# A change to a kernel

A Trainium2 kernel in raw Bass. Each change is traced through the code before it is run; then its result is given, and at the end why.

## The inputs

From the reference program:

~~~python
kernel_name = 'mk_gnn_resnorm_d1_gnn_r8_8547be'
_drawn_inputs = setup_inputs
def setup_inputs(seed: int=0):
    np.random.seed(seed)
    _w = jnp.asarray
    def _rec_inputs():
        import jax
        import jax.numpy as jnp
        _gk = jax.random.key(seed)
        x = -0.0001006 + 1 * jax.random.normal(jax.random.fold_in(_gk, 1), (12500, 96), jnp.float32)
        _s = jax.random.randint(jax.random.fold_in(_gk, 2), (200000,), 0, 12500, jnp.int32)
        _d = jax.random.randint(jax.random.fold_in(_gk, 3), (200000,), 0, 12500, jnp.int32)
        _loop = jnp.arange(12500, dtype=jnp.int32)
        src = jnp.concatenate([_s, _d, _loop])
        dst = jnp.concatenate([_d, _s, _loop])
        _o = jnp.argsort(dst, stable=True)
        src = src[_o]
        dst = dst[_o]
        edge_attr_96 = 5.93493e-05 + 1.00006 * jax.random.normal(jax.random.fold_in(_gk, 11), (412500, 96), jnp.float32)
        return (x, src, dst, edge_attr_96)
    x, src, dst, edge_attr_96 = _rec_inputs()
    def _L0_gnn_setup():
        import jax, jax.numpy as jnp
        import numpy as np
        N_NODES = 6250
        N_EDGES = 100000
        IN_DIM = 96
        NUM_HEADS = 8
        HEAD_DIM = IN_DIM // NUM_HEADS
        key = jax.random.key(seed)
        ks = jax.random.split(key, 11)
        s = 1.0 / np.sqrt(IN_DIM)
        return {'x': jax.random.normal(ks[0], (N_NODES, IN_DIM), dtype=jnp.float32), 'edge_index': jax.random.randint(ks[1], (2, N_EDGES), 0, N_NODES, dtype=jnp.int64), 'edge_attr': jax.random.normal(ks[2], (N_EDGES, IN_DIM), dtype=jnp.float32), 'Wq': jax.random.normal(ks[3], (IN_DIM, IN_DIM), dtype=jnp.float32) * s, 'bq': jax.random.normal(ks[4], (IN_DIM,), dtype=jnp.float32) * s, 'Wk': jax.random.normal(ks[5], (IN_DIM, IN_DIM), dtype=jnp.float32) * s, 'bk': jax.random.normal(ks[6], (IN_DIM,), dtype=jnp.float32) * s, 'We': jax.random.normal(ks[7], (IN_DIM, IN_DIM), dtype=jnp.float32) * s, 'be': jax.random.normal(ks[8], (IN_DIM,), dtype=jnp.float32) * s, 'Wv': jax.random.normal(ks[9], (IN_DIM, IN_DIM), dtype=jnp.float32) * s, 'bv': jax.random.normal(ks[10], (IN_DIM,), dtype=jnp.float32) * s}
    _L0_gnn_all = _L0_gnn_setup()
    _L0_gnn_in = {k: v for k, v in _L0_gnn_all.items() if k in ('Wq', 'bq', 'Wk', 'bk', 'We', 'be', 'Wv', 'bv')}
    del _L0_gnn_all
    return {'x': x, 'src': src, 'dst': dst, 'edge_attr_96': edge_attr_96, 'L0_gnn_Wq': _L0_gnn_in['Wq'], 'L0_gnn_bq': _L0_gnn_in['bq'], 'L0_gnn_Wk': _L0_gnn_in['Wk'], 'L0_gnn_bk': _L0_gnn_in['bk'], 'L0_gnn_We': _L0_gnn_in['We'], 'L0_gnn_be': _L0_gnn_in['be'], 'L0_gnn_Wv': _L0_gnn_in['Wv'], 'L0_gnn_bv': _L0_gnn_in['bv']}
def setup_inputs(seed=0):
    import zlib
    import numpy as np
    out = dict(_drawn_inputs(seed))
    spreads = {}
    factors = {}
    for name, (base, spread) in spreads.items():
        noise = np.random.default_rng([zlib.crc32(name.encode()), seed]).standard_normal(out[name].shape)
        drawn = base * np.exp(spread * noise) if base else spread * noise
        out[name] = jnp.asarray(drawn.astype(out[name].dtype))
    for name, factor in factors.items():
        out[name] = (out[name] * factor).astype(out[name].dtype)
    return out
~~~

## The kernel

This version passes the check below. Parts that the changes do not touch are left out, as marked.

~~~python
from contextlib import ExitStack
import concourse.bass as bass
from concourse import mybir
ALU = mybir.AluOpType
ACT = mybir.ActivationFunctionType
AX_X = mybir.AxisListType.X
F32 = mybir.dt.float32
BF16 = mybir.dt.bfloat16
I32 = mybir.dt.int32
I16 = mybir.dt.int16
P = 128
HEADS = 8
G = 4
CHUNK = P * G
WIN = 32
WIN_SHIFT = 5
PARTS = 3
SUM_LAG = 5
DEPTH = 4
MSG_RING = 8
OUT_RING = 8
TURN_DST = 9
SQ = 32
SEL = WIN * PARTS
SEL_READ = 106
SEL_LOAD = 102
RING = 8
HALF = RING // 2
EA_RING = 16
EA_GROUP = 4
EA_AHEAD = 16
IDX_RING = 16
IDX_GROUP = 4
IDX_AHEAD = 8
NP = 125
NP16 = 112
BATCH = 4
NOWHERE = -1.0e6
def at_least(engine, sem, value):
    if not (isinstance(value, int) and value <= 0):
        engine.wait_ge(sem, value)
def run_steps(engine, step, chunks, lag, round_values=None, lead=0, unroll=RING, ahead=0):
    rounds = (chunks - 1 - ahead) // unroll
    for s in range(-lead, unroll):
        step(s, s % unroll, None)
    with engine.Fori(1, rounds) as i:
        values = [None] * unroll if round_values is None else round_values(i)
        for u in range(unroll):
            step(i * unroll + u, u, values[u])
    for s in range(rounds * unroll, chunks + lag):
        step(s, s % unroll, None)
def run_batches(engine, step, batches, lag, shift=0, unroll=4):
    rounds = (batches - 1 - shift) // unroll
    for b in range(unroll + shift):
        step(b, b % unroll)
    with engine.Fori(1, rounds) as i:
        for u in range(unroll):
            step(i * unroll + u + shift, (u + shift) % unroll)
    for b in range(rounds * unroll + shift, batches + lag):
        step(b, b % unroll)
def gnn_kernel(nc, x, src, dst, edge_attr, Wq, bq, Wk, bk, We, be, Wv, bv, out):
    N, D = x.shape
    E = src.shape[0]
    HD = D // HEADS
    DA = D + 1
    DZ = D + HEADS
    C = (E + CHUNK - 1) // CHUNK
    FULL = E // CHUNK
    DUP = C * CHUNK - E
    NQ = 115
    NJ = FULL // NQ
    TILES = N // NP
    N_PAD = (N + WIN + P - 1) // P * P
    QSCALE = float(HD) ** -0.5
    EPS_LN = 1e-5
    assert NQ * NJ == FULL and FULL == C - 1 and NP * TILES == N
    BATCHES = TILES // BATCH
    assert TILES % BATCH == 0 and BATCHES % 4 == 1 and 1 << WIN_SHIFT == WIN
    assert N_PAD < 1 << 15 and SEL <= P
    assert G * D + WIN <= 512 and D % SQ == 0 and P % SQ == 0 and BATCH * max(DZ, NP) <= 512 and NQ * G <= 512 and BATCH % 2 == 0
    kv_dram = nc.dram_tensor("kv_table", (N, 2 * D), F32)
    q_dram = nc.dram_tensor("q_table", (N_PAD * PARTS, D), BF16)
    dst16_dram = nc.dram_tensor("dst_by_chunk", (C * CHUNK,), I16)
    base_dram = nc.dram_tensor("chunk_base", (C,), I32)
    extra_dram = nc.dram_tensor("chunk_extra_windows", (C,), I32)
    with ExitStack() as ctx:
        def sb(name, shape, dt=F32):
            return ctx.enter_context(nc.sbuf_tensor(name, shape, dt))
        def sem(name):
            return ctx.enter_context(nc.semaphore(name))
        iota_i = sb("iota_i", [P, P], I32)
        part_i = sb("part_i", [P, 1], I32)
        iota = sb("iota", [P, P])
# ... lines 94 to 104 left out
        ea = ea_mem[0:D, :].rearrange("p (c e) -> p c e", e=CHUNK)
# ... lines 106 to 110 left out
        msg = msg_mem[:, :].rearrange("p (c g f) -> p c g f", g=G, f=DZ)
# ... lines 112 to 131 left out
        rel = sb("rel", [P, C * G])
# ... lines 133 to 136 left out
        eaT = sb("eaT", [DA, DEPTH, CHUNK])
        away = sb("away", [SEL, 2, CHUNK], BF16)
        ohT = sb("ohT", [SEL, MSG_RING, CHUNK], BF16)
        oh = sb("oh", [P, DEPTH, G, WIN])
        kqe = sb("kqe", [P, G, D])
        raw_score = sb("raw_score", [P, G * HEADS])
        score = sb("score", [P, 2, G * HEADS])
# ... lines 144 to 147 left out
        x_res = spare[:, 0:4 * BATCH * D].rearrange("p (u j d) -> p u j d", j=BATCH, d=D)
        y = kv_mem[:, 0:OUT_RING * BATCH * D].rearrange("p (u j d) -> p u j d", j=BATCH, d=D)
        z_inv = sb("z_inv", [P, 2, BATCH, HEADS])
        y_stats = sb("y_stats", [P, 2, BATCH, 6])
        mean_var = sb("mean_var", [P, 2, BATCH, 2])
        eps = sb("eps", [P, 1])
        std = sb("std", [P, 2, BATCH])
        std_inv = sb("std_inv", [P, 2, BATCH])
        shift = sb("shift", [P, 2, BATCH])
        bank = [ctx.enter_context(nc.psum_tensor(f"bank{i}", [P, 512], F32)) for i in range(8)]
        e_ps = [bank[i][:, 0:G * D] for i in range(DEPTH)]
        sum_ps = [bank[i][0:DZ, G * D:G * D + WIN] for i in range(DEPTH)]
        q_ps = bank[DEPTH:2 * DEPTH]
        iota_made = sem("iota_made")
        ident_step = sem("ident_step")
        ident_ready = sem("ident_ready")
        ones_ready = sem("ones_ready")
        zero_set = sem("zero_set")
        w_kvq_in = sem("w_kvq_in")
        w_e_in = sem("w_e_in")
        dst_in = sem("dst_in")
        src_in = sem("src_in")
        src_end_in = sem("src_end_in")
        src_float = sem("src_float")
        src_turned = sem("src_turned")
# ... lines 173 to 209 left out
        pe_step = sem("pe_step")
        ea_turned = sem("ea_turned")
# ... lines 212 to 217 left out
        exp_done = sem("exp_done")
        msg_ready = sem("msg_ready")
# ... lines 220 to 261 left out
        NODE_PARTS = [(0, NP16), (NP16, NP)]
        def landed_half(engine, c, u):
            if isinstance(c, int):
                engine.wait_ge(dst_b_in[u // HALF], 16 * (c // RING + 1))
            else:
                engine.wait_ge(dst_b_in[u // HALF], (c - u) * (16 // RING) + 16)
        def landed(engine, sems, c, u, per_load):
            if isinstance(c, int):
                engine.wait_ge(sems[u], per_load * (c // RING + 1))
            else:
                engine.wait_ge(sems[u], (c - u) * (per_load // RING) + per_load)
        IN_TAB = "these tables hold a chunk's least destination and how many further windows it has"
        def load_bases(engine, first):
            return nc.values_load_multi_w_load_instructions(
                base_tab[0:1, bass.ds(first, RING)], engines=(engine.engine,), min_val=0, max_val=N - 1,
                skip_runtime_bounds_check_because=IN_TAB)[1]
        def taken(engine, sem, value=1):
            engine.wait_ge(sem, value)
            engine.sem_clear(sem)
        f_looked = sem("f_looked")
        def further_pass(engine, chunk, every=None):
            reach = engine.value_load(most[0:1, 0:1], min_val=0, max_val=N // WIN)
            with engine.If(reach > 0):
                with engine.Fori(0, C) as c:
                    if every is not None:
                        every(c)
                    extra = engine.value_load(extra_tab[0:1, bass.ds(c, 1)], min_val=0, max_val=N // WIN)
                    with engine.If(extra > 0):
                        chunk(c, extra)
                    engine.sem_inc(f_looked, 1)
        def wait_all(engine, sems):
            for u in range(4):
                engine.wait_ge(sems[u], 32 * ((BATCHES - u + 3) // 4))
        def wait_batch(engine, sems, b, u):
            ring = len(sems)
            engine.wait_ge(sems[u], 32 * (b // ring + 1) if isinstance(b, int) else (b - u) * (32 // ring) + 32)
        def within(node):
            return nc.s_assert_within(node, 0, N - 1, skip_runtime_bounds_check_because=
                                      "a chunk's windows end with the one that holds its greatest destination")
        def load_edges(engine, s, g):
            count = min(EA_GROUP, C - s) if isinstance(s, int) else EA_GROUP
            whole = count - 1 if isinstance(s, int) and s + count == C else count
            parts = [(s * CHUNK, g * EA_GROUP, whole)] + ([(E - CHUNK, g * EA_GROUP + whole, 1)] if whole < count else [])
            for edge, slot, chunks in parts:
                for k in range(0, D, SQ):
                    engine.dma_start(ea[k:k + SQ, slot:slot + chunks, :].rearrange("i c (b f) -> i (c b) f", f=SQ),
                                     edge_attr[bass.ds(edge, chunks * CHUNK), k:k + SQ].rearrange(
                                         "(b i) f -> i b f", i=SQ)).then_inc(ea_in[g], 16)
        def landed_edges(engine, c, u):
            if isinstance(c, int):
                last = c // EA_GROUP == (C - 1) // EA_GROUP
                engine.wait_ge(ea_in[u // EA_GROUP], 16 * (D // SQ) * (c // EA_RING + (2 if last else 1)))
            else:
                engine.wait_ge(ea_in[u // EA_GROUP], (c - u) * (16 * (D // SQ) // EA_RING) + 16 * (D // SQ))
        def load_destinations(engine, s, h):
            count = min(HALF, C - s) if isinstance(s, int) else HALF
            engine.dma_start(dst_b[:, h * HALF:h * HALF + count, :], dst16_dram[bass.ds(s * CHUNK, count * CHUNK)].rearrange(
                "(a c r) -> a c r", a=1, c=count).to_broadcast((SEL_LOAD, count, CHUNK))).then_inc(dst_b_in[h], 16)
        def load_x(engine, b, h):
            for lo, hi in NODE_PARTS:
                engine.dma_start(x_in[lo:hi, h, :, :], x_t[lo:hi, bass.ds(b * BATCH, BATCH), :]).then_inc(x_in_landed[h], 16)
# ... lines 323 to 325 left out
            def node_batch(b, u):
                if not isinstance(b, int) or 4 <= b < BATCHES:
                    sp.wait_ge(x_turned, b - 3)
                    load_x(sp, b, u)
                if not isinstance(b, int) or b >= 3:
                    m, um = b - 3, (u - 3) % 4
                    sp.wait_ge(kv_evac_act, m + 1)
                    sp.wait_ge(kv_evac_dve, m + 1)
                    for lo, hi in NODE_PARTS:
                        sp.dma_start(kv_t[lo:hi, bass.ds(m * BATCH, BATCH), :], kv_out[lo:hi, um, :, :]).then_inc(kv_stored[um], 16)
# ... lines 336 to 342 left out
            def load_queries(u, base):
                sp.dma_start(q_win[:, u, :], q_dram[bass.ds(base * PARTS, SEL_READ), :]).then_inc(q_win_in[u], 16)
            def half_round(s, h, bases):
                sp.wait_ge(pe_step, s - HALF)
                sp.sem_inc(loads_allowed, 1)
                for k in range(min(HALF, C - s) if isinstance(s, int) else HALF):
                    base = sp.value_load(base_tab[0:1, bass.ds(s + k, 1)], min_val=0, max_val=N - 1) if bases is None else bases[k]
                    load_queries(h * HALF + k, base)
# ... lines 351 to 356 left out
            def store_queries(b, u):
                sp.wait_ge(q_parts_ready, b + 1)
                for lo, hi in NODE_PARTS:
                    sp.dma_start(q_t[lo:hi, bass.ds(b * BATCH, BATCH), :, :], q_out[lo:hi, u, :, :, :]).then_inc(q_stored[u], 16)
# ... lines 361 to 377 left out
            def first_edge_of(c):
                return nc.s_assert_within(c * CHUNK - (c // (C - 1)) * DUP, 0, E - CHUNK,
                                          skip_runtime_bounds_check_because="c is below C")
            def further(c, extra):
                base = sp.value_load(base_tab[0:1, bass.ds(c, 1)], min_val=0, max_val=N - 1)
                first_edge = first_edge_of(c)
                for k in range(0, D, SQ):
                    sp.dma_start(ea[k:k + SQ, 0, :].rearrange("i (b f) -> i b f", f=SQ),
                                 edge_attr[bass.ds(first_edge, CHUNK), k:k + SQ].rearrange("(b i) f -> i b f", i=SQ)).then_inc(f_ea_in, 16)
                sp.dma_start(dst_b[0:SEL, 0, :], dst16_dram[bass.ds(c * CHUNK, CHUNK)].rearrange(
                    "(a r) -> a r", a=1).to_broadcast((SEL, CHUNK))).then_inc(f_dst_in, 16)
                sp.dma_start(q_win[0:SEL, 0, :], q_dram[bass.ds(base * PARTS, SEL), :]).then_inc(f_q_win_in, 16)
                with sp.Fori(0, extra) as j:
                    taken(sp, f_load_go)
                    row = within(base + (j + 1) * WIN)
                    sp.dma_start(q_win[0:SEL, 0, :], q_dram[bass.ds(row * PARTS, SEL), :]).then_inc(f_q_win_in, 16)
                taken(sp, f_chunk_done)
            def load_res(b, u):
                for lo, hi in NODE_PARTS:
                    sp.dma_start(x_res[lo:hi, u, :, :], x_t[lo:hi, bass.ds(b * BATCH, BATCH), :]).then_inc(x_res_in[u], 16)
# ... lines 398 to 402 left out
            def output(b, u):
                if not isinstance(b, int) or 1 <= b and b + 3 < BATCHES:
                    sp.wait_ge(res_added, b)
                    load_res(b + 3, (u + 3) % 4)
                if not isinstance(b, int) or b >= 2:
                    v = (u - 2) % OUT_RING
                    sp.wait_ge(y_ready, b - 1)
                    for lo, hi in NODE_PARTS:
                        sp.dma_start(out_t[lo:hi, bass.ds((b - 2) * BATCH, BATCH), :], y[lo:hi, v, :, :]).then_inc(y_stored[v], 16)
# ... lines 412 to 415 left out
        def _(pool):
# ... lines 417 to 456 left out
            pool.dma_start(base_dram[0:FULL].rearrange("(q j) -> q j", j=NJ), lohi_i[0:NQ, 0, :]).then_inc(range_stored, 16)
            pool.dma_start(extra_dram[0:FULL].rearrange("(q j) -> q j", j=NJ), lohi_i[0:NQ, 3, :]).then_inc(range_stored, 16)
            pool.dma_start(base_dram[FULL:C].rearrange("(a r) -> a r", a=1), lohi_end_i[:, 0:1]).then_inc(range_stored, 16)
            pool.dma_start(extra_dram[FULL:C].rearrange("(a r) -> a r", a=1), lohi_end_i[:, 3:4]).then_inc(range_stored, 16)
            pool.wait_ge(range_stored, 64)
            pool.dma_start(base_tab[:, :], base_dram.rearrange("(a c) -> a c", a=1)).then_inc(tabs_in, 16)
            pool.dma_start(extra_tab[:, :], extra_dram.rearrange("(a c) -> a c", a=1)).then_inc(tabs_in, 16)
            pool.dma_start(base_all[:, :], base_dram.rearrange("(a c) -> a c", a=1).to_broadcast((P, C))).then_inc(tabs_in, 16)
            wait_all(pool, kv_stored)
            def step(s, u, _):
                slot = u % RING
                at_least(pool, msg_ready, s - RING + 1)
                if u % IDX_GROUP == 0:
                    pool.wait_ge(src_copied, s + IDX_GROUP if not isinstance(s, int) else min(s + IDX_GROUP, C))
                pool.sem_inc(slots_taken, 1)
                for g in range(G):
                    pool.indirect_dma_start(kv[:, slot, g, :], None, kv_dram[:, :],
                                            bass.IndirectOffsetOnAxis(ap=src_idx[:, u, g:g + 1], axis=0)
                                            ).then_inc(kv_in[slot], 16)
            run_steps(pool, step, C, 0, unroll=IDX_RING)
            def gather(c):
                taken(pool, f_src_in)
                for g in range(G):
                    pool.indirect_dma_start(kv[:, 0, g, :], None, kv_dram[:, :],
                                            bass.IndirectOffsetOnAxis(ap=src_idx[:, 0, g:g + 1], axis=0)
                                            ).then_inc(f_kv_in, 16)
            def further(c, extra):
                pool.sem_inc(f_looked, 1)
            pool.wait_ge(most_ready, 1)
            further_pass(pool, further, gather)
            def finish(b, u):
                if not isinstance(b, int) or b < BATCHES:
                    pool.wait_ge(y_attended, b + 1)
                    wait_batch(pool, x_res_in, b, u % 4)
                    nc.gpsimd.tensor_tensor(y[0:NP, u, :, :], y[0:NP, u, :, :], x_res[0:NP, u % 4, :, :], ALU.add).then_inc(res_added, 1)
                if not isinstance(b, int) or b >= 2:
                    w = u % 2
                    pool.wait_ge(std_inverted, b - 1)
                    nc.gpsimd.tensor_tensor(shift[0:NP, w, :], zero[0:NP, 0:1].to_broadcast((NP, BATCH)), mean_var[0:NP, w, :, 0],
                                            ALU.subtract).then_inc(mean_negated, 1)
                    pool.wait_ge(mean_negated, b - 1)
                    nc.gpsimd.tensor_tensor(shift[0:NP, w, :], shift[0:NP, w, :], std_inv[0:NP, w, :], ALU.mult).then_inc(coef_ready, 1)
            run_batches(pool, finish, BATCHES, 2, 0, OUT_RING)
        @block.tensor
        def _(pe):
# ... lines 502 to 527 left out
            def turn(j, nat, ps, turned):
                for g in range(G):
                    last = nc.tensor.transpose(ps[:, g * NQ:(g + 1) * NQ],
                                               nat[:, j * CHUNK + g * P:j * CHUNK + (g + 1) * P], ident[0:NQ, 0:NQ])
                last.then_inc(turned, 1)
# ... lines 533 to 543 left out
            def query_batch(b, u):
                at_least(pe, q_first_off, b - 3)
                for j in range(BATCH):
                    last = nc.tensor.matmul(bank[2 + u][0:NP, j * D:(j + 1) * D], xT[:, (b * BATCH + j) * NP:(b * BATCH + j + 1) * NP],
                                            w_kvq[:, 2 * D:3 * D], start=True, stop=True)
                last.then_inc(q_done, 1)
# ... lines 550 to 559 left out
            def step(s, u, _):
                n, v, w = s - SUM_LAG, u % DEPTH, (u - SUM_LAG) % MSG_RING
                projecting = not isinstance(s, int) or s < C
                summing = not isinstance(s, int) or n >= 0
                if projecting:
                    pe.wait_ge(ea_turned, s + 1)
                    for g in range(G):
                        if g == 1:
                            pe.wait_ge(ohT_built, s + 1)
                        nc.tensor.matmul(e_ps[v][:, g * D:(g + 1) * D], eaT[:, v, g * P:(g + 1) * P],
                                         w_e[:, :], start=True, stop=True)
                    landed(pe, q_win_in, s, u, 16)
                    for g in range(G):
                        last = nc.tensor.matmul(q_ps[v][:, g * D:(g + 1) * D], ohT[:, u, g * P:(g + 1) * P], q_win[0:SEL, u, :],
                                                start=(g == 0), stop=(g == G - 1), skip_group_check=True)
                else:
                    pe.wait_ge(msg_ready, n + 1)
                if summing:
                    for g in range(G):
                        last = nc.tensor.matmul(sum_ps[v], msg[:, w, g, :], oh[:, w % DEPTH, g, :],
                                                start=(g == 0), stop=(g == G - 1), skip_group_check=True)
                last.then_inc(pe_step, 1)
            run_steps(pe, step, C, SUM_LAG)
            def further(c, extra):
                def add_queries(first):
                    taken(pe, f_ohT_built)
                    taken(pe, f_q_win_in, 16)
                    for g in range(G):
                        last = nc.tensor.matmul(q_ps[0][:, g * D:(g + 1) * D], away[:, 0, g * P:(g + 1) * P], q_win[0:SEL, 0, :],
                                                start=first and g == 0, stop=(g == G - 1), skip_group_check=True)
                    last.then_inc(f_q_added, 1)
                taken(pe, f_turned)
                for g in range(G):
                    last = nc.tensor.matmul(e_ps[0][:, g * D:(g + 1) * D], eaT[:, 0, g * P:(g + 1) * P], w_e[:, :],
                                            start=True, stop=True)
                last.then_inc(f_e_ready, 1)
                add_queries(True)
                with pe.Fori(0, extra) as j:
                    add_queries(False)
                taken(pe, f_msg_ready)
                with pe.Fori(0, extra) as j:
                    taken(pe, f_oh_built)
                    for g in range(G):
                        last = nc.tensor.matmul(sum_ps[1], msg[:, 0, g, :], oh[:, 0, g, :],
                                                start=(g == 0), stop=(g == G - 1))
                    last.then_inc(f_sums_ready, 1)
                    taken(pe, f_acc_added)
                pe.sem_inc(f_chunk_done, 1)
                pe.sem_inc(f_chunk_done_act, 1)
# ... lines 609 to 612 left out
            def turn_back(b, u):
                h = u % 2
                at_least(pe, y_attended, b - 1)
                for j in range(BATCH):
                    last = nc.tensor.transpose(bank[h][0:NP, j * DZ:(j + 1) * DZ], acc_cols[:, b * BATCH + j, :], ident[0:DZ, 0:DZ])
                last.then_inc(acc_turned, 1)
# ... lines 619 to 621 left out
        def _(act):
# ... lines 623 to 626 left out
            def node_batch(b, u):
                h = u % 2
                if not isinstance(b, int) or b < BATCHES:
                    act.wait_ge(x_turned, b + 1)
                    nc.scalar.copy(xT[0:D, bass.ds(b * (BATCH * NP), BATCH * NP)], bank[h][0:D, 0:BATCH * NP]).then_inc(x_copied, 1)
                if not isinstance(b, int) or b >= 1:
                    m, um = b - 1, (u - 1) % 4
                    if not isinstance(b, int) or m >= 4:
                        wait_batch(act, kv_stored, m - 4, um)
                    act.wait_ge(kv_done, m * 2 + 1)
                    nc.scalar.copy(kv_out[0:NP, um, 0:2, :], bank[2 + 2 * (1 - h)][0:NP, 0:4 * D].rearrange(
                        "p (j d) -> p j d", d=2 * D)).then_inc(kv_evac_act, 1)
            run_batches(act, node_batch, BATCHES, 1, 1)
            def copy_sources(s, u):
                count = max(0, min(IDX_GROUP, C - s)) if isinstance(s, int) else IDX_GROUP
                if count > 0:
                    nc.scalar.copy(src_idx[:, u:u + count, :], src_tab[:, bass.ds(s * G, count * G)].rearrange(
                        "p (c g) -> p c g", g=G)).then_inc(src_copied, count)
# ... lines 645 to 647 left out
            def query_batch(b, u):
                if not isinstance(b, int) or b < BATCHES:
                    act.wait_ge(q_done, b + 1)
                    if not isinstance(b, int) or b >= 4:
                        wait_batch(act, q_stored, b - 4, u)
                    nc.scalar.copy(q_out[0:NP, u, :, 0, :], bank[2 + u][0:NP, 0:BATCH * D].rearrange(
                        "p (j d) -> p j d", d=D)).then_inc(q_first, 1)
                if not isinstance(b, int) or b >= 1:
                    act.wait_ge(q_first_off, b)
                    nc.scalar.copy(q_out[0:NP, (u - 1) % 4, :, 1, :], q_rest[0:NP, (u - 1) % 2, :, :]).then_inc(q_second, 1)
            act.wait_ge(zero_set, 1)
            run_batches(act, query_batch, BATCHES, 1, 1)
            act.wait_ge(node_id_ready, 1)
            def step(s, u, _):
                m, t, w = s - 1, s + DEPTH, (u + DEPTH) % RING
                if not isinstance(s, int) or 0 <= m < C:
                    act.wait_ge(score_ready, m + 1)
                    nc.scalar.activation(msg[:, (u - 1) % MSG_RING, :, D:DZ],
                                         score[:, (u - 1) % 2, :].rearrange("p (g h) -> p g h", g=G), ACT.Exp).then_inc(exp_done, 1)
                if not isinstance(s, int) or t < C:
                    if w % HALF == 0:
                        landed_half(act, t, w)
                    nc.scalar.activation(away[:, u % 2, :], dst_b[0:SEL, w, :], ACT.Abs,
                                         bias=minus_id[:, bass.ds(t, 1)]).then_inc(away_done, 1)
                    act.wait_ge(away_done, t + 1)
                    nc.scalar.activation(ohT[:, w, :], away[:, u % 2, :], ACT.Relu, bias=1.0, scale=-1.0).then_inc(ohT_built, 1)
                    if isinstance(s, int) and s == -1:
                        nc.scalar.copy(accT[:, N // 2:N], zero[:, 0:1].to_broadcast((P, N - N // 2))).then_inc(acc_zeroed, 1)
                    if w % HALF == HALF - 1 and (not isinstance(t, int) or t + HALF + 1 < C):
                        load_destinations(act, t + HALF + 1, w // HALF)
                if u % IDX_GROUP == 0 and (not isinstance(s, int) or s >= 0):
                    copy_sources(s + IDX_AHEAD, (u + IDX_AHEAD) % IDX_RING)
                if u % EA_GROUP == EA_AHEAD % EA_GROUP and (not isinstance(s, int) or 0 <= s and s + EA_AHEAD < C):
                    if isinstance(s, int) and s == 0:
                        act.wait_ge(ea_turned, EA_GROUP)
                        act.wait_ge(pe_step, 1)
                    load_edges(act, s + EA_AHEAD, (u + EA_AHEAD) % EA_RING // EA_GROUP)
            run_steps(act, step, C, 1, lead=DEPTH, unroll=IDX_RING, ahead=EA_AHEAD + EA_GROUP)
            def further(c, extra):
                taken(act, f_score_ready)
                nc.scalar.activation(msg[:, 0, :, D:DZ], score[:, 0, :].rearrange("p (g h) -> p g h", g=G),
                                     ACT.Exp).then_inc(f_exp_done, 1)
                taken(act, f_chunk_done_act)
            def sources(c):
                nc.scalar.copy(src_idx[:, 0, :], src_tab[:, bass.ds(c * G, G)]).then_inc(f_src_in, 1)
                act.wait_ge(f_kv_in, (c + 1) * (16 * G))
            act.wait_ge(most_ready, 1)
            further_pass(act, further, sources)
            act.wait_ge(eps_set, 1)
            def output(b, u):
                if not isinstance(b, int) or 1 <= b <= BATCHES:
                    h = (u - 1) % 2
                    act.wait_ge(var_ready, b)
                    nc.scalar.activation(std[0:NP, h, :], mean_var[0:NP, h, :, 1], ACT.Sqrt, bias=eps[0:NP, 0:1]).then_inc(rooted, 1)
                if not isinstance(b, int) or b >= 2:
                    v = (u - 2) % OUT_RING
                    act.wait_ge(coef_ready, b - 1)
                    for j in range(BATCH):
                        last = nc.scalar.activation(y[0:NP, v, j, :], y[0:NP, v, j, :], ACT.Identity,
                                                    scale=std_inv[0:NP, v % 2, j:j + 1], bias=shift[0:NP, v % 2, j:j + 1])
                    last.then_inc(y_ready, 1)
            run_batches(act, output, BATCHES, 2, 0, OUT_RING)
        @block.vector
        def _(dve):
            nc.vector.memset(eps[:, :], EPS_LN).then_inc(eps_set, 1)
            nc.vector.memset(zero[:, :], 0.0).then_inc(zero_set, 1)
            dve.wait_ge(iota_made, 3)
            nc.vector.tensor_copy(iota[:, :], iota_i[:, :]).then_inc(ident_step, 1)
            nc.vector.tensor_copy(part[:, :], part_i[:, :]).then_inc(ident_step, 1)
            nc.vector.tensor_scalar(sel_row_i[:, :], sel_row_i[:, :], 9, None, ALU.logical_shift_right).then_inc(ident_step, 1)
            dve.wait_ge(ident_step, 3)
            nc.vector.tensor_copy(sel_row[:, :], sel_row_i[:, :]).then_inc(ident_step, 1)
            nc.vector.tensor_tensor(ident[:, :], iota[:, :], part[:, 0:1].to_broadcast((P, P)), ALU.is_equal).then_inc(ident_ready, 1)
            dve.wait_ge(w_kvq_in, 16 * 6)
            nc.vector.tensor_scalar(w_kvq[:, 2 * D:3 * D], w_kvq[:, 2 * D:3 * D], QSCALE, None, ALU.mult).then_inc(w_q_scaled, 1)
            rows = dst_nat.rearrange("q (j r) -> q j r", j=NJ)
            rel_v, src_v = [tab[:, 0:FULL * G].rearrange("p (q j g) -> p q j g", j=NJ, g=G) for tab in (rel, src_tab)]
            def node_batch(m):
                if m >= 4:
                    wait_batch(dve, kv_stored, m - 4, m % 4)
                dve.wait_ge(kv_done, m * 2 + 2)
                nc.vector.tensor_copy(kv_out[0:NP, m % 4, 2:4, :], bank[2 + 2 * (m % 2) + 1][0:NP, 0:4 * D].rearrange(
                    "p (j d) -> p j d", d=2 * D)).then_inc(kv_evac_dve, 1)
            def destinations(j):
                if j == 0:
                    dve.wait_ge(dst_float, 1)
                nc.vector.tensor_reduce(lohi[0:NQ, 0, j:j + 1], rows[:, j, :], AX_X, ALU.min).then_inc(range_step, 1)
                dve.wait_ge(dst_turned, j + 1)
                ps = bank[6][:, 0:G * NQ].rearrange("p (g q) -> p q g", g=G)
                nc.vector.tensor_copy(rel_v[:, :, j, :], ps).then_inc(rel_made, 1)
            def sources(j):
                nc.vector.tensor_reduce(lohi[0:NQ, 1, j:j + 1], rows[:, j, :], AX_X, ALU.max).then_inc(range_step, 1)
                dve.wait_ge(src_turned, j + 1)
                ps = bank[7][:, 0:G * NQ].rearrange("p (g q) -> p q g", g=G)
                nc.vector.tensor_copy(src_v[:, :, j, :], ps).then_inc(src_made, 1)
            def ends():
                dve.wait_ge(ends_in, 32)
                nc.vector.tensor_reduce(lohi_end[:, 0:1], dst_end_row, AX_X, ALU.min).then_inc(range_step, 1)
                nc.vector.tensor_reduce(lohi_end[:, 1:2], dst_end_row, AX_X, ALU.max).then_inc(range_step, 1)
                nc.vector.tensor_copy(rel[:, FULL * G:C * G], dst_end[:, :]).then_inc(rel_made, 1)
                dve.wait_ge(src_end_in, 16)
                nc.vector.tensor_copy(src_tab[:, FULL * G:C * G], src_end[:, :]).then_inc(src_made, 1)
            def ranges():
                reduced = 2 * NJ + 2
                dve.wait_ge(range_step, reduced)
                nc.vector.tensor_copy(lohi_i[0:NQ, 0, :], lohi[0:NQ, 0, :]).then_inc(range_step, 1)
                nc.vector.tensor_tensor(lohi_i[0:NQ, 2, :], lohi[0:NQ, 1, :], lohi[0:NQ, 0, :], ALU.subtract).then_inc(range_step, 1)
                nc.vector.tensor_copy(lohi_end_i[:, 0:1], lohi_end[:, 0:1]).then_inc(range_step, 1)
                nc.vector.tensor_tensor(lohi_end_i[:, 2:3], lohi_end[:, 1:2], lohi_end[:, 0:1], ALU.subtract).then_inc(range_step, 1)
                dve.wait_ge(range_step, reduced + 4)
                nc.vector.tensor_scalar(lohi_i[0:NQ, 3, :], lohi_i[0:NQ, 2, :], WIN_SHIFT, None, ALU.logical_shift_right).then_inc(range_step, 1)
                dve.wait_ge(range_step, reduced + 5)
                nc.vector.tensor_scalar(lohi_end_i[:, 3:4], lohi_end_i[:, 2:3], WIN_SHIFT, None, ALU.logical_shift_right).then_inc(range_ready, 1)
            def tables():
                dve.wait_ge(tabs_in, 48)
                nc.vector.tensor_reduce(most[:, :], extra_tab[:, :], AX_X, ALU.max).then_inc(most_ready, 1)
                dve.wait_ge(most_ready, 1)
                dve.wait_ge(rel_made, NJ + 1)
                nc.vector.tensor_scalar(minus_id[:, :], base_all[0:SEL, :], sel_row[0:SEL, 0:1], -1.0,
                                        ALU.add, ALU.mult).then_inc(node_id_ready, 1)
                rel_cg = rel[:, :].rearrange("p (c g) -> p c g", g=G)
                nc.vector.tensor_tensor(rel_cg, rel_cg, base_all[:, :].unsqueeze(2).to_broadcast((P, C, G)),
                                        ALU.subtract).then_inc(node_id_ready, 1)
                dve.wait_ge(node_id_ready, 2)
                repeated = [min(P, DUP - g * P) for g in range(G) if g * P < DUP]
                for g, rows in enumerate(repeated):
                    nc.vector.memset(rel[0:rows, FULL * G + g:FULL * G + g + 1], NOWHERE).then_inc(node_id_ready, 1)
                dve.wait_ge(node_id_ready, 2 + len(repeated))
            for b in range(1, BATCHES + 1):
# ... lines 777 to 786 left out
            def query_batch(b, u):
                if not isinstance(b, int) or b < BATCHES:
                    dve.wait_ge(q_first, b + 1)
                    at_least(dve, q_parts_ready, b - 1)
                    nc.vector.tensor_tensor(q_rest[0:NP, u % 2, :, :], bank[2 + u][0:NP, 0:BATCH * D].rearrange("p (j d) -> p j d", d=D),
                                            q_out[0:NP, u, :, 0, :], ALU.subtract).then_inc(q_first_off, 1)
                if not isinstance(b, int) or b >= 1:
                    dve.wait_ge(q_second, b)
                    nc.vector.tensor_tensor(q_out[0:NP, (u - 1) % 4, :, 2, :], q_rest[0:NP, (u - 1) % 2, :, :],
                                            q_out[0:NP, (u - 1) % 4, :, 1, :], ALU.subtract).then_inc(q_parts_ready, 1)
            for b in range(BATCHES + 1):
                query_batch(b, b % 4)
                if b == BATCHES // 2:
                    tables()
            def step(s, u, base):
                a, m, n, t = s, s - 1, s - SUM_LAG, s + DEPTH
                ua, um, v = u % RING, (u - 1) % RING, u % DEPTH
                scores = not isinstance(s, int) or 0 <= a < C
                messages = not isinstance(s, int) or 0 <= m < C
                sums = not isinstance(s, int) or n >= 0
                if not isinstance(s, int) or s >= 0:
                    dve.wait_ge(pe_step, a + 1)
                if messages:
                    nc.vector.tensor_tensor(oh[:, um % DEPTH, :, :], iota[:, 0:WIN].unsqueeze(1).to_broadcast((P, G, WIN)),
                                            rel[:, bass.ds(m * G, G)].unsqueeze(2).to_broadcast((P, G, WIN)),
                                            ALU.is_equal)
                if not isinstance(s, int) or 1 <= a <= C:
                    dve.wait_ge(score_ready, a)
                elif a > C:
                    dve.wait_ge(acc_added, n)
                if isinstance(s, int) and n == 0:
                    dve.wait_ge(acc_zeroed, 3)
                if sums:
                    if base is None:
                        base = dve.value_load(base_tab[0:1, bass.ds(n, 1)], min_val=0, max_val=N - 1)
                    acc = accT[0:DZ, bass.ds(base, WIN)]
                    nc.vector.tensor_tensor(acc, sum_ps[v], acc, ALU.add).then_inc(acc_added, 1)
                if scores:
                    landed(dve, kv_in, a, ua, 16 * G)
                    nc.vector.tensor_tensor(kqe[:, :, :], kv[:, ua, :, 0:D],
                                            q_ps[v][:, 0:G * D].rearrange("p (g d) -> p g d", g=G), ALU.mult).then_inc(kq_done, 1)
                    dve.wait_ge(kq_done, a + 1)
                    nc.vector.tensor_tensor(kqe[:, :, :], kqe[:, :, :],
                                            e_ps[v].rearrange("p (g d) -> p g d", g=G), ALU.mult).then_inc(kqe_done, 1)
                if scores:
                    dve.wait_ge(kqe_done, a + 1)
                    nc.vector.tensor_reduce(raw_score[:, :], kqe[:, :, :].rearrange("p g (h d) -> p (g h) d", d=HD),
                                            AX_X, ALU.add).then_inc(heads_summed, 1)
                if messages:
                    dve.wait_ge(exp_done, m + 1)
                    nc.vector.tensor_tensor(msg[:, um % MSG_RING, :, 0:D].rearrange("p g (h d) -> p g h d", d=HD),
                                            kv[:, um, :, D:2 * D].rearrange("p g (h d) -> p g h d", d=HD),
                                            msg[:, um % MSG_RING, :, D:DZ].unsqueeze(3).to_broadcast((P, G, HEADS, HD)),
                                            ALU.mult).then_inc(msg_ready, 1)
                if not isinstance(s, int) or t < C:
                    w = (u + DEPTH) % EA_RING
                    if w % EA_GROUP == 0:
                        landed_edges(dve, t, w)
                    nc.vector.transpose(eaT[0:D, v, :], ea[:, w, :]).then_inc(ea_turned, 1)
                if isinstance(s, int) and s == -1:
                    nc.vector.memset(accT[:, 0:N // 2], 0.0).then_inc(acc_zeroed, 1)
                if scores:
                    dve.wait_ge(heads_summed, a + 1)
                    nc.vector.tensor_scalar(score[:, ua % 2, :], raw_score[:, :], -5.0, 5.0, ALU.max, ALU.min).then_inc(score_ready, 1)
            run_steps(dve, step, C, SUM_LAG, lambda i: [base for k in range(2) for base in load_bases(dve, i * EA_RING + k * RING - SUM_LAG)],
                      lead=DEPTH, unroll=EA_RING, ahead=DEPTH + EA_GROUP)
            def further(c, extra):
                base = dve.value_load(base_tab[0:1, bass.ds(c, 1)], min_val=0, max_val=N - 1)
                def find_queries():
                    taken(dve, f_id_set)
                    nc.vector.tensor_tensor(f_ohT, dst_b[0:SEL, 0, :], f_node_id[:, 0:1].to_broadcast((SEL, CHUNK)),
                                            ALU.is_equal).then_inc(f_ohT_built, 1)
                    taken(dve, f_q_added)
                nc.vector.tensor_scalar(f_node_id[:, :], minus_id[:, bass.ds(c, 1)], -1.0, None, ALU.mult).then_inc(f_id_set, 1)
                taken(dve, f_ea_in, 16 * (D // SQ))
                nc.vector.transpose(eaT[0:D, 0, :], ea[:, 0, :]).then_inc(f_turned, 1)
                taken(dve, f_dst_in, 16)
                find_queries()
                with dve.Fori(0, extra) as j:
                    dve.sem_inc(f_load_go, 1)
                    nc.vector.tensor_scalar(f_node_id[:, :], f_node_id[:, :], float(WIN), None, ALU.add).then_inc(f_id_set, 1)
                    find_queries()
                dve.wait_ge(f_kv_in, (c + 1) * (16 * G))
                nc.vector.tensor_tensor(kqe[:, :, :], kv[:, 0, :, 0:D],
                                        q_ps[0][:, 0:G * D].rearrange("p (g d) -> p g d", g=G), ALU.mult).then_inc(f_kq_done, 1)
                taken(dve, f_kq_done)
                taken(dve, f_e_ready)
                nc.vector.tensor_tensor(kqe[:, :, :], kqe[:, :, :],
                                        e_ps[0].rearrange("p (g d) -> p g d", g=G), ALU.mult).then_inc(f_kqe_done, 1)
                taken(dve, f_kqe_done)
                nc.vector.tensor_reduce(raw_score[:, :], kqe[:, :, :].rearrange("p g (h d) -> p (g h) d", d=HD),
                                        AX_X, ALU.add).then_inc(f_heads_summed, 1)
                taken(dve, f_heads_summed)
                nc.vector.tensor_scalar(score[:, 0, :], raw_score[:, :], -5.0, 5.0, ALU.max, ALU.min).then_inc(f_score_ready, 1)
                taken(dve, f_exp_done)
                nc.vector.tensor_tensor(msg[:, 0, :, 0:D].rearrange("p g (h d) -> p g h d", d=HD),
                                        kv[:, 0, :, D:2 * D].rearrange("p g (h d) -> p g h d", d=HD),
                                        msg[:, 0, :, D:DZ].unsqueeze(3).to_broadcast((P, G, HEADS, HD)),
                                        ALU.mult).then_inc(f_msg_ready, 1)
                nc.vector.tensor_copy(f_rel[:, :], rel[:, bass.ds(c * G, G)]).then_inc(f_rel_set, 1)
                taken(dve, f_rel_set)
                with dve.Fori(0, extra) as j:
                    nc.vector.tensor_scalar(f_rel[:, :], f_rel[:, :], float(-WIN), None, ALU.add).then_inc(f_rel_set, 1)
                    taken(dve, f_rel_set)
                    nc.vector.tensor_tensor(f_oh, iota[:, 0:WIN].unsqueeze(1).to_broadcast((P, G, WIN)),
                                            f_rel[:, :].unsqueeze(2).to_broadcast((P, G, WIN)),
                                            ALU.is_equal).then_inc(f_oh_built, 1)
                    taken(dve, f_sums_ready)
                    acc = accT[0:DZ, bass.ds(within(base + (j + 1) * WIN), WIN)]
                    nc.vector.tensor_tensor(acc, sum_ps[1], acc, ALU.add).then_inc(f_acc_added, 1)
            further_pass(dve, further)
            def output(b, u):
# ... lines 899 to 904 left out
                if first:
                    dve.wait_ge(acc_turned, b + 1)
                    nc.vector.tensor_scalar(zi, sums[:, :, D:DZ], 1e-6, None, ALU.add).then_inc(z_step, 1)
                if first:
                    dve.wait_ge(z_step, 2 * b + 1)
                    nc.vector.reciprocal(zi, zi).then_inc(z_step, 1)
                if first:
# ... lines 912 to 914 left out
                    nc.vector.tensor_tensor(yb.rearrange("p j (h d) -> p j h d", d=HD),
                                            sums[:, :, 0:D].rearrange("p j (h d) -> p j h d", d=HD),
                                            zi.unsqueeze(3).to_broadcast((NP, BATCH, HEADS, HD)), ALU.mult).then_inc(y_attended, 1)
                if second:
                    dve.wait_ge(res_added, b)
# ... lines 920 to 936 left out
_INS = ['x', 'src', 'dst', 'edge_attr_96', 'L0_gnn_Wq', 'L0_gnn_bq', 'L0_gnn_Wk', 'L0_gnn_bk',
        'L0_gnn_We', 'L0_gnn_be', 'L0_gnn_Wv', 'L0_gnn_bv']
def kernel(**inputs):
# ... lines 940 to 945 left out
    for name in _INS:
        a = _np.ascontiguousarray(inputs[name])
        arrays[f"in_{name}_dram"] = a
        args.append(nc.dram_tensor(f"in_{name}_dram", a.shape, _mybir.dt.from_np(a.dtype), kind="ExternalInput").ap())
    args.append(nc.dram_tensor("out_0_dram", inputs["x"].shape, _mybir.dt.float32, kind="ExternalOutput").ap())
# ... lines 951 to 954 left out
~~~

## The check

Each version is built for the chip and then run in the instruction-level simulator with its race detector on. The run must end, and the outputs must be finite and agree with the reference within bounds. A version can fail by a data race, a semaphore race, a deadlock, NaN or inf, wrong values, a read of memory that it has not written, or a refusal by the build. The simulator fills memory that was never written with NaN and refuses most reads of bytes that still belong to an earlier tile.

## Change 1, to the kernel above

~~~diff
--- before.py
+++ after.py
@@ -17,6 +17,7 @@
 PARTS = 3
 SUM_LAG = 5
 DEPTH = 4
+TURN_LEAD = 3
 MSG_RING = 8
 OUT_RING = 8
 TURN_DST = 9
@@ -28,7 +29,7 @@
 HALF = RING // 2
 EA_RING = 16
 EA_GROUP = 4
-EA_AHEAD = 16
+EA_AHEAD = 15
 IDX_RING = 16
 IDX_GROUP = 4
 IDX_AHEAD = 8
@@ -77,7 +78,7 @@
     BATCHES = TILES // BATCH
     assert TILES % BATCH == 0 and BATCHES % 4 == 1 and 1 << WIN_SHIFT == WIN
     assert N_PAD < 1 << 15 and SEL <= P
-    assert G * D + WIN <= 512 and D % SQ == 0 and P % SQ == 0 and BATCH * max(DZ, NP) <= 512 and NQ * G <= 512 and BATCH % 2 == 0
+    assert G * D + 2 * WIN + G * HEADS <= 512 and D % SQ == 0 and P % SQ == 0 and BATCH * max(DZ, NP) <= 512 and NQ * G <= 512 and BATCH % 2 == 0
     kv_dram = nc.dram_tensor("kv_table", (N, 2 * D), F32)
     q_dram = nc.dram_tensor("q_table", (N_PAD * PARTS, D), BF16)
     dst16_dram = nc.dram_tensor("dst_by_chunk", (C * CHUNK,), I16)
@@ -157,6 +158,8 @@
         bank = [ctx.enter_context(nc.psum_tensor(f"bank{i}", [P, 512], F32)) for i in range(8)]
         e_ps = [bank[i][:, 0:G * D] for i in range(DEPTH)]
         sum_ps = [bank[i][0:DZ, G * D:G * D + WIN] for i in range(DEPTH)]
+        weight_ps = [bank[i][:, G * D + WIN:G * D + WIN + G * HEADS] for i in range(DEPTH)]
+        column_ps = [bank[i][:, G * D + WIN + G * HEADS:G * D + 2 * WIN + G * HEADS] for i in range(DEPTH)]
         q_ps = bank[DEPTH:2 * DEPTH]
         iota_made = sem("iota_made")
         ident_step = sem("ident_step")
@@ -663,7 +666,8 @@
                 if not isinstance(s, int) or 0 <= m < C:
                     act.wait_ge(score_ready, m + 1)
                     nc.scalar.activation(msg[:, (u - 1) % MSG_RING, :, D:DZ],
-                                         score[:, (u - 1) % 2, :].rearrange("p (g h) -> p g h", g=G), ACT.Exp).then_inc(exp_done, 1)
+                                         score[:, (u - 1) % 2, :].rearrange("p (g h) -> p g h", g=G), ACT.Exp)
+                    nc.scalar.activation(weight_ps[(u - 1) % DEPTH], score[:, (u - 1) % 2, :], ACT.Exp).then_inc(exp_done, 1)
                 if not isinstance(s, int) or t < C:
                     if w % HALF == 0:
                         landed_half(act, t, w)
@@ -677,10 +681,7 @@
                         load_destinations(act, t + HALF + 1, w // HALF)
                 if u % IDX_GROUP == 0 and (not isinstance(s, int) or s >= 0):
                     copy_sources(s + IDX_AHEAD, (u + IDX_AHEAD) % IDX_RING)
-                if u % EA_GROUP == EA_AHEAD % EA_GROUP and (not isinstance(s, int) or 0 <= s and s + EA_AHEAD < C):
-                    if isinstance(s, int) and s == 0:
-                        act.wait_ge(ea_turned, EA_GROUP)
-                        act.wait_ge(pe_step, 1)
+                if (u + EA_AHEAD) % EA_GROUP == 0 and (not isinstance(s, int) or 0 <= s and s + EA_AHEAD < C):
                     load_edges(act, s + EA_AHEAD, (u + EA_AHEAD) % EA_RING // EA_GROUP)
             run_steps(act, step, C, 1, lead=DEPTH, unroll=IDX_RING, ahead=EA_AHEAD + EA_GROUP)
             def further(c, extra):
@@ -798,18 +799,16 @@
                 query_batch(b, b % 4)
                 if b == BATCHES // 2:
                     tables()
+            for i in range(DEPTH):
+                nc.vector.tensor_copy(column_ps[i], iota[:, 0:WIN])
             def step(s, u, base):
-                a, m, n, t = s, s - 1, s - SUM_LAG, s + DEPTH
+                a, m, n, t = s, s - 1, s - SUM_LAG, s + TURN_LEAD
                 ua, um, v = u % RING, (u - 1) % RING, u % DEPTH
                 scores = not isinstance(s, int) or 0 <= a < C
                 messages = not isinstance(s, int) or 0 <= m < C
                 sums = not isinstance(s, int) or n >= 0
                 if not isinstance(s, int) or s >= 0:
                     dve.wait_ge(pe_step, a + 1)
-                if messages:
-                    nc.vector.tensor_tensor(oh[:, um % DEPTH, :, :], iota[:, 0:WIN].unsqueeze(1).to_broadcast((P, G, WIN)),
-                                            rel[:, bass.ds(m * G, G)].unsqueeze(2).to_broadcast((P, G, WIN)),
-                                            ALU.is_equal)
                 if not isinstance(s, int) or 1 <= a <= C:
                     dve.wait_ge(score_ready, a)
                 elif a > C:
@@ -834,22 +833,25 @@
                                             AX_X, ALU.add).then_inc(heads_summed, 1)
                 if messages:
                     dve.wait_ge(exp_done, m + 1)
+                    nc.vector.tensor_tensor(oh[:, um % DEPTH, :, :], column_ps[um % DEPTH].unsqueeze(1).to_broadcast((P, G, WIN)),
+                                            rel[:, bass.ds(m * G, G)].unsqueeze(2).to_broadcast((P, G, WIN)),
+                                            ALU.is_equal)
                     nc.vector.tensor_tensor(msg[:, um % MSG_RING, :, 0:D].rearrange("p g (h d) -> p g h d", d=HD),
                                             kv[:, um, :, D:2 * D].rearrange("p g (h d) -> p g h d", d=HD),
-                                            msg[:, um % MSG_RING, :, D:DZ].unsqueeze(3).to_broadcast((P, G, HEADS, HD)),
-                                            ALU.mult).then_inc(msg_ready, 1)
+                                            weight_ps[um % DEPTH].rearrange("p (g h) -> p g h", g=G).unsqueeze(3).to_broadcast(
+                                                (P, G, HEADS, HD)), ALU.mult).then_inc(msg_ready, 1)
                 if not isinstance(s, int) or t < C:
-                    w = (u + DEPTH) % EA_RING
+                    w = (u + TURN_LEAD) % EA_RING
                     if w % EA_GROUP == 0:
                         landed_edges(dve, t, w)
-                    nc.vector.transpose(eaT[0:D, v, :], ea[:, w, :]).then_inc(ea_turned, 1)
+                    nc.vector.transpose(eaT[0:D, w % DEPTH, :], ea[:, w, :]).then_inc(ea_turned, 1)
                 if isinstance(s, int) and s == -1:
                     nc.vector.memset(accT[:, 0:N // 2], 0.0).then_inc(acc_zeroed, 1)
                 if scores:
                     dve.wait_ge(heads_summed, a + 1)
                     nc.vector.tensor_scalar(score[:, ua % 2, :], raw_score[:, :], -5.0, 5.0, ALU.max, ALU.min).then_inc(score_ready, 1)
             run_steps(dve, step, C, SUM_LAG, lambda i: [base for k in range(2) for base in load_bases(dve, i * EA_RING + k * RING - SUM_LAG)],
-                      lead=DEPTH, unroll=EA_RING, ahead=DEPTH + EA_GROUP)
+                      lead=TURN_LEAD, unroll=EA_RING, ahead=DEPTH + EA_GROUP)
             def further(c, extra):
                 base = dve.value_load(base_tab[0:1, bass.ds(c, 1)], min_val=0, max_val=N - 1)
                 def find_queries():
~~~

### Trace

1. The hunks in order.
 - `TURN_LEAD = 3` is new, and `EA_AHEAD` goes from 16 to 15.
 - The PSUM width assert now sums 384 + 64 + 32 = 480 columns.
 - `weight_ps[i]` is columns 416:448 and `column_ps[i]` is columns 448:480 of banks 0 to 3. `e_ps` (0:384) and `sum_ps` (384:416) lie in the same banks.
 - ACT: a second Exp writes `weight_ps[(u - 1) % DEPTH]`, and `exp_done` moves to it.
 - ACT: the edge-load condition changes, and two waits (`ea_turned`, `pe_step`) go.
 - DVE: four copies of `iota` go into `column_ps`; `t` becomes `s + TURN_LEAD`; the `oh` build moves after the `exp_done` wait and reads `column_ps`; the message multiply reads `weight_ps`; the `eaT` slot becomes `w % DEPTH`; the lead becomes 3.

2. Are the operands legal? ACT writes fp32 to PSUM. The `oh` compare has one PSUM input (`column_ps`) beside `rel`, and the multiply has one (`weight_ps`) beside `kv`. The Trainium skill's PSUM page allows VectorE at most one tensor input from PSUM, so both are legal. All operands start at partition 0. The 480 columns fit 512, so the regions do not overlap. Closed.

3. Does a matmul with `start=True` destroy `column_ps`? The same page says `first_mm` clears bits over the bank and not data, and unwritten bytes stay readable by VectorE. `e_ps` and `sum_ps` matmuls write only columns 0:416. The columns copied once stay intact. Closed.

4. Are the setup copies ordered with earlier users of banks 0 to 3? They follow `query_batch(BATCHES, ...)` with BATCHES = 25. DVE has waited `q_first` 25, which follows ACT's node batches and the last `q_done`. PE's chunk step 0 waits `ea_turned` 1, which DVE increments after the copies. PE lines 550 to 559 are left out and are not guessed at. The printed lines order the copies.

5. Edge ring. C = 806 (412500 / 512 rounded up). ACT at s=1 loads chunks 16..19 into slots 0..3. It has passed `act.wait_ge(score_ready, m + 1)` = 1, which closes DVE step 0; the transposes of t=0..3 come earlier in that stream. In general s loads over chunks s-1..s+2, and DVE step s-1 has turned through s+2. The removed `ea_turned` and `pe_step` waits served s=0, where no score wait existed; loads now begin at s=1, and `score_ready` 1 implies both.
 ACT rounds: (805 - 19) // 16 = 49, so the loop ends at s=783. s=781 loads 796..799, s=785 loads 800..803, and s=789 loads 804 and 805 in two parts. `landed_edges` in the DVE loop at u=13 has w=0, t=16i+16, and waits 48(i+2), the right count. Closed.

6. `eaT` slots. s=-3 gives u=13, w=0, slot 0. At DVE step s the slot is (s+3)%4 = (s-1)%4, last read by PE step s-1. `dve.wait_ge(pe_step, a + 1)` asks for s+1, so PE is past it. Closed.

7. `oh` and `msg`. DVE step m+1 writes `oh[m%4]`, last read by PE step m+1 (n = m-4); DVE has waited `pe_step` m+2. PE step s while projecting reads chunk n=s-5; `ea_turned` s+1 comes from DVE step s-3, after message s-4. Good. The first Exp has no increment, but the second follows it on the same ACT queue, which the skill calls strict FIFO, so `exp_done` covers both. `score[:, m%2]` is rewritten at DVE step m+2, after `exp_done` m+1. Closed.

8. Banks in the steady state. ACT writes `weight_ps[m%4]` after `score_ready` m+1, and DVE reads it and `column_ps[m%4]` at step m+1. Which bank may PE be writing? After DVE step m the count of `ea_turned` is m+4, so PE reaches at most step m+3. PE step m+4, the next in bank m%4, waits `ea_turned` m+5, and DVE makes that at step m+1 after both reads. Before its `exp_done` wait, DVE step m+1 touches bank (m+1)%4 and the query banks. So the bank has one user at a time while PE projects.

9. Banks in the tail. For s >= 806 PE does not wait on `ea_turned`. It runs `pe.wait_ge(msg_ready, n + 1)` and then four matmuls into `sum_ps[v]`, v = s%4. What covers the new users of the bank?
 Take s=806: v=2, n=801, the wait is `msg_ready` 802, which fires when DVE step 802 makes message 801. Bank 2 is also the bank of m=802. ACT's second Exp for m=802 writes `weight_ps[2]` after `score_ready` 803, at the end of DVE step 802. DVE reads `column_ps[2]` and `weight_ps[2]` at step 803, and only then raises `msg_ready` to 803. PE step 806 needs 802, so it waits for neither.

10. Could PE be held elsewhere? PE step 805 waits `ea_turned` 806, made at DVE step 802 (t=805), still before the m=802 accesses. DVE step 803 waits `pe_step` 804, which does not include step 806; ACT's Exp waits only `score_ready`. So neither direction is ordered.
 Steps 807, 808 and 809 repeat it: 807 (bank 3) waits 803 against m=803; 808 (bank 0) waits 804 against m=804; 809 (bank 1) waits 805 against m=805. Step 810 waits `msg_ready` 806, the last message, and is ordered.

11. Did the older code have this? There the last uses of bank 802%4 were the sum add and the `e_ps` multiply at DVE step 802, both before `msg_ready` 802, so `n + 1` sufficed. The new accesses come one message later, so the tail wait is one short.

12. Does it matter, as the bytes differ (384:416 against 416:480)? The PSUM page says a TensorE write and a ScalarE or VectorE access in the same bank and quadrant collide even at disjoint columns. `sum_ps` covers partitions 0:104, hence all four quadrants, and the new regions cover 128. Timing makes overlap plausible: after PE step 805 the wait for 806 is already met, so its matmuls follow at once while ACT and DVE handle chunk 802.

13. Weighing. Steps 2 to 8 close. The fault of steps 9 to 12 is an unordered sharing of a PSUM bank in the last four projected chunks' tail, PE steps 806 to 809 against ACT's `weight_ps` write and DVE's reads. No wait cycle, wrong count or unwritten read appears in the printed lines. The lack of order holds on every schedule, while overlap in time depends on it; the forecast is a race reported as a PSUM bank conflict near the end of the chunk pass.

Verdict before the run: it fails with a data race (chance of passing: 17 in 100).

### Result

The version failed with a data race.

~~~text
PsumBankConflict: PSUM bank conflict (core 0): PE WRITE(bank2) and the earlier Activation WRITE(bank2) both use PSUM bank 2, partitions 0-31, and nothing orders them: the earlier instruction is Activation instruction #4324 and engine PE is only synchronized with Activation instructions through #4322.
Prior Instruction I-3653 : ACT Activation out=[dt.float32@bank2_set+416:[[512, 128], [1, 32]]] in=[dt.float32@score_set:[[64, 128], [1, 32]], 0, 1, 0] func=ActivationFunctionType.Exp  update:S[exp_done]++1
Current Instruction I-2590 :  PE Matmult wait:S[msg_ready]>=802 out=[dt.float32@bank2_set+384:[[512, 104], [1, 32]]] in=[dt.float32@oh_set+128:[[512, 128], [1, 32]], dt.float32@msg_mem_set+416:[[3328, 128], [1, 104]]] start_tensor_calc=True stop_tensor_calc=False tile_size=(128, 128) tile_position=(0, 0) 
~~~

## Trying a fix

Step 9 names it: the message's PE wait `msg_ready` >= 802 is step 806's `n + 1`, in bank 2. The ACT Exp (#4324, bank2+416) is chunk 802's `weight_ps` write; PE is synchronized only through #4322. Tail steps need one message more, capped at `C`.

~~~diff
--- before.py
+++ after.py
@@ -577,5 +577,5 @@
                                                 start=(g == 0), stop=(g == G - 1), skip_group_check=True)
                 else:
-                    pe.wait_ge(msg_ready, n + 1)
+                    pe.wait_ge(msg_ready, min(n + 2, C))
                 if summing:
                     for g in range(G):
~~~

PE steps 806 to 809 now wait for 803 to 806, so the Exp and both DVE reads in each bank come first; step 810 keeps 806. No cycle arises: message 806 comes from DVE step 806, which needs only `pe_step` 807, and PE step 806 needs message 803. The remaining risk is a hidden fault later, in left-out lines between the chunk pass and `turn_back`, or wrong values. Chance of passing: 91 in 100.

The patched version passed the check.

The run confirms that waiting for one message more orders the four tail steps; the patched version was not run on a chip. The patch cures the fault and gives up only the overlap of PE's tail sums with the next chunk's message. In the forecast, "needs only `pe_step` 807" holds among PE's counts alone: DVE step 806 also waits for `score_ready` 806 and `exp_done` 806. No other printed place needs mending.

## Why change 1 failed

The deciding rule is in the Trainium skill's PSUM page: engines are kept apart by bank and quadrant, not by address. Before the change, a bank's last uses, the sum add and the `e_ps` multiply, came before the message that `n + 1` counts. By that page, an overlap on a chip raises `PSUM_COLLISION` and can drop writes; whether these overlap is not run.

The trace in hindsight. Steps 9 and 10 decided it, and they hold. The message's `msg_mem` offset 416 is ring slot 1, which is 801 % 8, so it is the matmul for n = 801.

Step 12 rightly called disjoint columns no defence. Step 4 names the left-out PE lines 550 to 559, and its conclusion is shown for the printed lines alone; step 7 infers from a FIFO queue that the first Exp is covered. The patched version keeps both arrangements and passed, so the check accepts them; the chip is not run. No second fault showed.

To carry over. When a change adds or moves an ACT or DVE access, read or write, in a PSUM bank and quadrant that matmuls write, recheck the waits before that access and each PE wait before the next matmul there, whatever the columns, especially in the tail, where a different semaphore and count replace the loop's wait.
